# A change to a kernel

A Trainium2 kernel in Tile for eight cores. Each change is traced through the code before it is run; then its result is given, and at the end why.

## The inputs

From the reference program:

~~~python
kernel_name = 'mk_vit_tower_cls_d1_tok_img1024_r4_543267'
~~~

The reference program's inputs, by name, type and shape, before any split over the cores:

~~~text
x: bfloat16 [32, 3, 96, 96]
cls_tok: bfloat16 [1, 1, 256]
L0_tok_cls_token: bfloat16 [1, 1, 256]
L0_tok_cls_pos_embedding: bfloat16 [1, 1, 256]
L0_tok_ln1_g: bfloat16 [768]
L0_tok_ln1_b: bfloat16 [768]
L0_tok_W: bfloat16 [768, 256]
L0_tok_bias: bfloat16 [256]
L0_tok_ln2_g: bfloat16 [256]
L0_tok_ln2_b: bfloat16 [256]
L0_attn_W: bfloat16 [768, 256]
L0_attn_b: bfloat16 [768]
L0_ffn_centroids: bfloat16 [8, 256]
L0_ffn_ln_g: bfloat16 [8, 256]
L0_ffn_ln_b: bfloat16 [8, 256]
L0_ffn_w1: bfloat16 [8, 1024, 256]
L0_ffn_b1: bfloat16 [8, 1024]
L0_ffn_w2: bfloat16 [8, 256, 1024]
L0_ffn_b2: bfloat16 [8, 256]
~~~

## The kernel

This version passes the check below.

~~~python
import numpy as np
import ml_dtypes
from concourse import mybir
import concourse.bass as bass
BF = mybir.dt.bfloat16
F32 = mybir.dt.float32
FR = mybir.dt.float32r
F16 = mybir.dt.float16
OP = mybir.AluOpType
ACTF = mybir.ActivationFunctionType
AX = mybir.AxisListType
G8 = [list(range(8))]
CORES = ("core_a", "core_b", "hbm")
EPS = 1e-5
CAP = 48
NB = CAP // 16
T = 38
def input_shard_spec():
    return {
        "x": (CORES, None, None, None),
        "L0_ffn_ln_g": (CORES, None),
        "L0_ffn_ln_b": (CORES, None),
        "L0_ffn_w1": (CORES, None, None),
        "L0_ffn_b1": (CORES, None),
        "L0_ffn_w2": (CORES, None, None),
    }
def _consts():
    pos = np.arange(36)
    hy, wx = pos // 6, pos % 6
    omega = (1.0 / np.float32(10000.0) ** (np.arange(64, dtype=np.float32) / np.float32(63))).astype(np.float32)
    xx = wx[:, None].astype(np.float32) * omega[None]
    yy = hy[:, None].astype(np.float32) * omega[None]
    pe36 = np.concatenate([np.sin(xx), np.cos(xx), np.sin(yy), np.cos(yy)], 1)
    pe = np.zeros((128, 256), np.float32)
    t_of = np.arange(128) % 64
    i_of = np.arange(128) // 64
    valid = t_of < T
    for i in range(2):
        pe[64 * i + 2:64 * i + 38] = pe36
    nd = np.zeros((2, 128), np.float32)
    for b in range(2):
        nd[b] = valid & ((t_of >= 2) | ((b == 0) & (i_of == 0)))
    dup = lambda b, p: t_of[p] < 2 and not (b == 0 and i_of[p] == 0)
    L = np.zeros((3, 128, 128), np.float32)
    for li, (bs, bd) in enumerate(((0, 0), (0, 1), (1, 1))):
        for p in range(128):
            if not valid[p]:
                continue
            if dup(bd, p):
                if t_of[p] == 1 and bs == 0:
                    L[li, 0, p] = 1.0
                continue
            for q in range(128):
                if nd[bs, q] and (bs < bd or q < p):
                    L[li, q, p] = 1.0
    mask = np.zeros((128, T), np.float32)
    maskt = np.zeros((128, T), np.float32)
    delta = np.zeros((128, T), np.float32)
    s_of = np.arange(T)
    for p in range(128):
        t = t_of[p]
        if t < T:
            mask[p] = np.where(s_of > t, -1e30, 0.0)
            maskt[p] = np.where(t > s_of, -1e30, 0.0)
            delta[p, t] = 1.0
    bones = (i_of[:, None] == i_of[None, :]).astype(np.float32)
    ind = np.zeros((128, 384), np.float32)
    patch = (t_of >= 2) & valid
    ind[0, 128:256] = patch
    ind[1, 256:384] = patch
    ind[2, 256:384] = t_of == 0
    ind[3, 256:384] = t_of == 1
    ind[4, 256:384] = t_of == 1
    pe_hi = pe.astype(ml_dtypes.bfloat16).astype(np.float32)
    pe_lo = pe - pe_hi
    row0 = np.zeros((128, 256), np.float32)
    row0[0, 0:128] = 1.0
    row0[0, 128:256] = ~valid
    e256 = np.tile(256.0 * np.arange(8), (128, 1))
    cb = np.concatenate([ind, pe_hi, pe_lo, row0, mask, maskt, delta, bones, L[0], L[1], L[2], nd[0][:, None], nd[1][:, None], e256], 1)
    kmask = np.zeros((128, 4), np.float32)
    for p in range(128):
        kmask[p, (p % 64) // 16] = 1.0
    cf = np.concatenate([kmask, (nd.T - 1.0) * 1e4, np.tile(np.arange(8.0), (128, 1)), np.eye(128)], 1)
    io = np.tile((256 * np.arange(8)[:, None] + np.arange(CAP)[None]).reshape(-1), (128, 1))
    return cb.astype(ml_dtypes.bfloat16), cf.astype(np.float32), io.astype(np.float16)
def kernel(tc, ins, outs):
    nc = tc.nc
    ET = mybir.EngineType
    with tc.sbuf_pool(name="sb", bufs=1) as pool, tc.psum_pool(name="ps", bufs=8) as pp:
        with tc.manual_schedule(engines={ET.PE, ET.DVE, ET.Activation}):
            _body(tc, nc, ins, outs, pool, pp)
def _body(tc, nc, ins, outs, pool, pp):
    ins = {k: v[(slice(None),) * len(v.shape)] for k, v in ins.items()}
    out = outs[0][:, :, :]
    cb_np, cf_np, io_np = _consts()
    cb_d = nc.inline_tensor(cb_np, name="cbf")
    cf_d = nc.inline_tensor(cf_np, name="cf32")
    io_d = nc.inline_tensor(io_np, name="cio")
    V, S, P, PE, Y = nc.vector, nc.scalar, nc.gpsimd, nc.tensor, nc.sync
    R2 = range(2)
    def sb(shape, dt, name):
        return pool.tile(shape, dt, name=name)
    def ps1(shape, dt, name):
        return pp.tile(shape, dt, name=name, tag="g")
    xt = sb([72, 16, 96], BF, "xt")
    xw = sb([72, 6, 16, 16], BF, "xw")
    idb = sb([128, 128], BF, "idb")
    W = sb([128, 2, 3, 256], BF, "W")
    NCB = cb_np.shape[1]
    cb = sb([128, NCB], BF, "cb")
    cf = sb([128, cf_np.shape[1]], F32, "cf")
    io = sb([128, 8 * CAP], F16, "io")
    wq = sb([128, 6, 256], BF, "wq")
    w1 = sb([128, 8, 256], BF, "w1")
    w2 = sb([128, 2, 1024], BF, "w2")
    gb1 = sb([128, 2, 2, 3], BF, "gb1")
    vec = sb([5, 256], BF, "vec")
    b2t = sb([8, 256], BF, "b2t")
    tbias = sb([1, 256], BF, "tbias")
    rows = sb([128, 768], BF, "rows")
    cen = sb([8, 256], BF, "cen")
    fgb = sb([128, 2, 2], BF, "fgb")
    fb1 = sb([128, 8], BF, "fb1")
    zb = sb([128, 512], BF, "zb")
    onesr = sb([128, 128], FR, "onesr")
    xT = sb([128, 6, 4, 64], FR, "xT")
    xsq = sb([128, 6, 4, 64], FR, "xsq")
    gW = sb([128, 6, 258], FR, "gW")
    V.memset(zb[:], 0.0)
    P.memset(idb[:], 0.0)
    P.affine_select(out=idb[:], in_=idb[:], compare_op=OP.not_equal, fill=1.0, base=0, pattern=[[-1, 128]], channel_multiplier=1)
    V.memset(rows[:], 0.0)
    Y.dma_start(out=xt[:], in_=ins["x"].rearrange("b c (h p) w -> (b c h) p w", p=16))
    S.dma_start(out=gb1[:, 0], in_=ins["L0_tok_ln1_g"].rearrange("(a q c) -> q a c", a=2, c=3))
    Y.dma_start(out=W[:], in_=ins["L0_tok_W"].rearrange("(a q c) d -> q a c d", a=2, c=3))
    S.dma_start(out=gb1[:, 1], in_=ins["L0_tok_ln1_b"].rearrange("(a q c) -> q a c", a=2, c=3))
    S.dma_start(out=tbias[:], in_=ins["L0_tok_bias"].unsqueeze(0))
    S.preload_act_table_set("natural_log_exp_and_others")
    Y.dma_start(out=cb[:], in_=cb_d[:, :])
    for j, (nm_, ap) in enumerate((("L0_tok_ln2_g", None), ("L0_tok_ln2_b", None), ("cls_tok", 0), ("L0_tok_cls_token", 0), ("L0_tok_cls_pos_embedding", 0))):
        P.dma_start(out=vec[j:j + 1], in_=ins[nm_].unsqueeze(0) if ap is None else ins[nm_][0])
    Y.dma_start(out=wq[:], in_=ins["L0_attn_W"].rearrange("(n p) c -> p n c", p=128))
    Y.dma_start(out=rows[0:1, 0:768], in_=ins["L0_attn_b"].unsqueeze(0))
    Y.dma_start(out=cf[:], in_=cf_d[:, :])
    Y.dma_start(out=fgb[:, 0, :], in_=ins["L0_ffn_ln_g"][0].rearrange("(n p) -> p n", p=128))
    Y.dma_start(out=fgb[:, 1, :], in_=ins["L0_ffn_ln_b"][0].rearrange("(n p) -> p n", p=128))
    Y.dma_start(out=w1[:], in_=ins["L0_ffn_w1"][0].rearrange("(n p) d -> p n d", p=128))
    Y.dma_start(out=cen[:], in_=ins["L0_ffn_centroids"])
    Y.dma_start(out=w2[:], in_=ins["L0_ffn_w2"][0].rearrange("(n p) f -> p n f", p=128))
    Y.dma_start(out=io[:], in_=io_d[:, :])
    Y.dma_start(out=fb1[:], in_=ins["L0_ffn_b1"][0].rearrange("(n p) -> p n", p=128))
    Y.dma_start(out=b2t[:], in_=ins["L0_ffn_b2"])
    o = 0
    def cut(n):
        nonlocal o
        o += n
        return cb[:, o - n:o]
    ind = cut(384)[0:5]
    peh, pel = cut(256), cut(256)
    e0 = cut(128)
    inv0 = cut(128)
    mask, maskt, delta = cut(T), cut(T), cut(T)
    bones = cut(128)
    Lm = [cut(128) for _ in range(3)]
    ndc = [cut(1), cut(1)]
    e256 = cut(8)
    kmask = cf[:, 0:4]
    ndb = cf[:, 4:6]
    e8 = cf[:, 6:14]
    idf = cf[:, 14:142]
    xTp = xT[:].rearrange("p c b t -> p (c b) t")
    xsp = xsq[:].rearrange("p c b t -> p (c b) t")
    V.memset(xTp[:, :, 0:2].bitcast(F32), 0.0)
    V.memset(xTp[:, :, 38:64].bitcast(F32), 0.0)
    V.memset(xsp[:, :, 0:2].bitcast(F32), 0.0)
    V.memset(xsp[:, :, 38:64].bitcast(F32), 0.0)
    V.memset(onesr[:].bitcast(F32), 1.0)
    V.memset(gW[:, :, 256:258].bitcast(F32), 1.0)
    epst = sb([128, 2], F32, "epst")
    onesb = sb([1, 128], BF, "onesb")
    V.memset(onesb[:], 1.0)
    V.memset(epst[:, 0:1], EPS)
    V.memset(epst[:, 1:2], EPS * EPS)
    Vt = [sb([128, 16, 17], BF, f"Vt{b}") for b in R2]
    pat = sb([128, 16, 17], BF, "pat")
    P.memset(pat[:], 0.0)
    P.memset(pat[0:1, :, 16:17], 1.0)
    for b in R2:
        P.memset(Vt[b][:, :, 16:17], 1.0)
    wi = [0]
    def warm(n, on=None, w=128):
        src = zb[:, 0:w] if on is None else on
        d = ps1([128, src.shape[1]], F32, f"warm{wi[0]}")
        wi[0] += 1
        for _ in range(n):
            PE.matmul(d[:], lhsT=zb[:, 0:128], rhs=src, start=True, stop=True)
    def bits(t):
        return t[:].bitcast(BF).rearrange("p (n two) -> p n two", two=2)[:, :, 1]
    warm(26)
    xps = [ps1([128, 3, 4, 36], F32, f"xps{a}") for a in range(2)]
    xtv = xt[:].rearrange("q p (w z) -> q w p z", w=6)
    V.tensor_copy(xw[:, 0:3], xtv[:, 0:3])
    V.tensor_copy(xw[:, 3:6], xtv[:, 3:6])
    g1f = sb([128, 6], F32, "g1f")
    S.copy(g1f[:], gb1[:, 0].rearrange("p a c -> p (a c)"))
    Wv = W[:].rearrange("p a c d -> p (a c) d")
    b1f = gb1[:, 1].rearrange("p a c -> p (a c)")
    for a in range(2):
        for w in range(6):
            PE.matmul(xps[a][:, :, :, w::6].rearrange("p c b h -> p b c h"), lhsT=xw[:, w, a * 8:a * 8 + 8].rearrange("q p z -> q (p z)"),
                      rhs=idb[0:72, 0:72], start=True, stop=True)
        if a == 0:
            warm(2)
    ccp = ps1([128, 256], F32, "ccp")
    for k in range(6):
        PE.matmul(ccp[:], lhsT=b1f[:, k:k + 1].broadcast_to([128, 128]), rhs=Wv[:, k], start=(k == 0), stop=False)
    PE.matmul(ccp[:], lhsT=onesb[:], rhs=tbias[:], start=False, stop=True)
    def gwv(k):
        V.tensor_scalar(gW[:, k, 0:256], Wv[:, k], g1f[:, k:k + 1], None, OP.mult)
    def gws(k):
        S.activation(gW[:, k, 0:256], Wv[:, k], ACTF.Copy, scale=g1f[:, k:k + 1])
    def xte(k):
        V.tensor_copy(xT[:, 3 * k:3 * k + 3, :, 2:38], xps[k][:])
    def xse(k):
        S.activation(xsq[:, 3 * k:3 * k + 3, :, 2:38], xps[k][:], ACTF.Square)
    gwv(0), gwv(1), gwv(2), xte(0), xte(1)
    gws(3), gws(4), gws(5)
    cbs = sb([128, 256], F32, "cbs")
    xse(0)
    xse(1)
    S.copy(cbs[:], ccp[:])
    def rsq(dst, var, eps=None, scale=1.0, bias=0.0):
        S.activation(dst, var, ACTF.Ln, bias=epst[:, 0:1] if eps is None else eps, scale=scale)
        S.activation(dst, dst, ACTF.Exp, scale=-0.5, bias=bias)
    def each(shape, dt, name):
        return [sb(shape, dt, f"{name}{b}") for b in R2]
    F = [128, 256]
    C1 = [128, 1]
    nm, msq, var, r1, r2, ra = (each(C1, F32, n) for n in ("nm", "msq", "var", "r1", "r2", "ra"))
    epm = each(C1, F32, "epm")
    u, z, wg, h, att, h1 = (each(F, F32, n) for n in ("u", "z", "wg", "h", "att", "hh"))
    st = [[sb([128, 6], F32, f"st{s}{b}") for b in R2] for s in range(3)]
    mv = [[sb([128, 2], F32, f"mv{s}{b}") for b in R2] for s in range(2)]
    xs0 = each(F, BF, "xs0")
    xsT = each([128, 2, 128], BF, "xsT")
    q = each([128, 2, 128], BF, "q")
    k_ = each([128, 2, 128], BF, "k")
    km = each([128, 4, 2, 128], BF, "km")
    WT = sb([128, 2, 768], BF, "WT")
    wps = {}
    def pe_wt(c):
        wps[c] = ps1([128, 768], BF, f"wps{c}")
        for n in range(6):
            PE.transpose(wps[c][:, n * 128:(n + 1) * 128], wq[:, n, c * 128:(c + 1) * 128], idb[:])
    yps, xp, qp, kp, vp = {}, {}, {}, {}, {}
    qps = {}
    def xTb(t, k, b):
        return t[:, k, 2 * b:2 * b + 2].rearrange("p i t -> p (i t)")
    def pe_y(b):
        yps[b] = ps1([128, 258], F32, f"yps{b}")
        for k in range(6):
            PE.matmul(yps[b][:], lhsT=xTb(xT, k, b), rhs=gW[:, k], start=(k == 0), stop=(k == 5))
    def pe_q(b):
        qps[b] = ps1([128, 128], F32, f"qps{b}")
        for k in range(6):
            PE.matmul(qps[b][:], lhsT=xTb(xsq, k, b), rhs=onesr[:], start=(k == 0), stop=(k == 5))
    csp = ps1([128, 256], F32, "csp")
    csb = sb([128, 256], F32, "csb")
    yps[0] = ps1([128, 258], F32, "yps0")
    for k in range(3):
        PE.matmul(yps[0][:], lhsT=xTb(xT, k, 0), rhs=gW[:, k], start=(k == 0), stop=False)
    for j, k in enumerate((0, 3, 1, 4, 2, 5)):
        PE.matmul(csp[:], lhsT=onesr[:], rhs=gW[:, k, 0:256], start=(j == 0), stop=(j == 5))
    S.activation(csb[:], csp[:], ACTF.Copy, scale=-1.0 / 768)
    for k in range(3, 6):
        PE.matmul(yps[0][:], lhsT=xTb(xT, k, 0), rhs=gW[:, k], start=False, stop=(k == 5))
    pe_q(0)
    gbp = ps1([128, 2, 256], F32, "gbp")
    PE.matmul(gbp[:, 0], lhsT=ind[:, 128:256], rhs=vec[:], start=True, stop=True)
    PE.matmul(gbp[:, 1], lhsT=ind[:, 256:384], rhs=vec[:], start=True, stop=False)
    PE.matmul(gbp[:, 1], lhsT=idb[:], rhs=peh, start=False, stop=False)
    PE.matmul(gbp[:, 1], lhsT=idb[:], rhs=pel, start=False, stop=True)
    pe_y(1)
    pe_q(1)
    pe_wt(0)
    pe_wt(1)
    drep = sb([128, T, 8], BF, "drep")
    P.tensor_copy(drep[:], delta.unsqueeze(2).broadcast_to([128, T, 8]))
    fgf = sb([128, 2], F32, "fgf")
    P.tensor_copy(fgf[:], fgb[:, 0])
    fb1f = sb([128, 8], F32, "fb1f")
    cenm = sb([8, 1], F32, "cenm")
    cens = sb([8, 256], F32, "cens")
    cenc = sb([8, 256], F32, "cenc")
    w1u = sb([128, 2, 1024], BF, "w1u")
    w1T = sb([128, 2, 1024], BF, "w1T")
    w2T = sb([128, 8, 256], BF, "w2T")
    wp1, wp2 = {}, {}
    def pe_w1(c):
        wp1[c] = ps1([128, 1024], BF, f"w1p{c}")
        for n in range(8):
            PE.transpose(wp1[c][:, n * 128:(n + 1) * 128], w1[:, n, c * 128:(c + 1) * 128], idb[:])
    def pe_w2(hh):
        wp2[hh] = ps1([128, 4, 256], BF, f"w2p{hh}")
        for n in range(4):
            for c in range(2):
                PE.transpose(wp2[hh][:, n, c * 128:(c + 1) * 128], w2[:, c, (hh * 4 + n) * 128:(hh * 4 + n + 1) * 128], idb[:])
    def s_msq(b):
        S.activation(msq[b][:], yps[b][:, 256:257], ACTF.Square, scale=1.0 / 768)
    def v_nm(b):
        V.tensor_copy(nm[b][:], yps[b][:, 256:257])
    def v_var(b):
        V.tensor_scalar(epm[b][:], msq[b][:], -1.0, EPS, OP.mult, OP.add)
        V.scalar_tensor_tensor(var[b][:], qps[b][:, 0:1], 1.0 / 768, msq[b][:], OP.mult, OP.max)
    def v_u(b):
        V.scalar_tensor_tensor(u[b][:], csb[:], nm[b][:], yps[b][:, 0:256], OP.mult, OP.add)
    def r_ln1(b):
        rsq(r1[b][:], var[b][:], eps=epm[b][:])
    def v_z(b):
        V.scalar_tensor_tensor(z[b][:], u[b][:], r1[b][:], cbs[:], OP.mult, OP.add)
    def v_bs(s, b, t):
        V.bn_stats(st[s][b][:], t)
    def v_ba(s, b):
        V.bn_aggr(mv[s][b][:], st[s][b][:])
    def v_w(b):
        V.scalar_tensor_tensor(wg[b][:], z[b][:], mv[0][b][:, 0:1], GB[:, 0], OP.subtract, OP.mult)
    def v_h(b):
        V.scalar_tensor_tensor(h[b][:], wg[b][:], r2[b][:], GB[:, 1], OP.mult, OP.add)
    def v_xs0(b):
        V.tensor_scalar(xs0[b][:], h[b][:], mv[1][b][:, 0:1], ra[b][:], OP.subtract, OP.mult)
    def pe_xp(b):
        xp[b] = ps1([128, 2, 128], BF, f"xp{b}")
        for c in range(2):
            PE.transpose(xp[b][:, c], xs0[b][:, c * 128:(c + 1) * 128], idb[:])
    def ev_w1(eng, c, lo, hi):
        (V.tensor_copy if eng is V else S.copy)(w1u[:, c, lo:hi], wp1[c][:, lo:hi])
    def sc_w1(c):
        P.tensor_scalar(w1T[:, c], w1u[:, c], fgf[:, c:c + 1], None, OP.mult)
    GB = sb([128, 2, 256], F32, "GB")
    pe_w1(0)
    pe_w1(1)
    s_msq(0)
    v_nm(0)
    v_var(0)
    r_ln1(0)
    v_u(0)
    S.copy(GB[:], gbp[:])
    v_z(0)
    v_bs(0, 0, z[0][:])
    s_msq(1)
    v_nm(1)
    v_ba(0, 0)
    rsq(r2[0][:], mv[0][0][:, 1:2])
    v_w(0)
    warm(4, bits(wg[0]))
    v_var(1)
    r_ln1(1)
    v_u(1)
    v_h(0)
    S.copy(WT[:, 0], wps[0][:])
    v_z(1)
    warm(4, bits(z[1]))
    v_bs(1, 0, h[0][:])
    warm(4, bits(h[0]))
    v_bs(0, 1, z[1][:])
    v_ba(1, 0)
    rsq(ra[0][:], mv[1][0][:, 1:2])
    v_ba(0, 1)
    rsq(r2[1][:], mv[0][1][:, 1:2])
    v_w(1)
    warm(4, bits(wg[1]))
    v_xs0(0)
    pe_xp(0)
    S.copy(WT[:, 1], wps[1][:])
    v_h(1)
    S.copy(xsT[0][:], xp[0][:])
    v_bs(1, 1, h[1][:])
    v_ba(1, 1)
    rsq(ra[1][:], mv[1][1][:, 1:2])
    v_xs0(1)
    def pe_qk(b):
        kp[b] = ps1([128, 2, 128], F32, f"kp{b}")
        qp[b] = ps1([128, 2, 128], F32, f"qp{b}")
        for n in (2, 3, 0, 1):
            dst = (qp if n < 2 else kp)[b][:, n % 2]
            PE.matmul(dst, lhsT=rows[:, n * 128:(n + 1) * 128], rhs=e0, start=True, stop=False)
            for c in range(2):
                PE.matmul(dst, lhsT=WT[:, c, n * 128:(n + 1) * 128], rhs=xsT[b][:, c], start=False, stop=(c == 1))
    def pe_v(b):
        vp[b] = ps1([128, 256], F32, f"vp{b}")
        PE.matmul(vp[b][:], lhsT=e0, rhs=rows[:, 512:768], start=True, stop=False)
        for c in range(2):
            PE.matmul(vp[b][:], lhsT=xsT[b][:, c], rhs=WT[:, c, 512:768], start=False, stop=(c == 1))
    def s_Vt(b):
        S.copy(Vt[b][:, :, 0:16], vp[b][:].rearrange("p (h d) -> p h d", d=16))
    def v_km(b, v):
        V.tensor_scalar(km[b][:, v], k_[b][:], kmask[:, v:v + 1], None, OP.mult)
    def s_km(b):
        S.activation(km[b][:, 0], k_[b][:], ACTF.Copy, scale=kmask[:, 0:1])
    mrep = mask.unsqueeze(1).broadcast_to([128, 8, T])
    mtrep = maskt.unsqueeze(1).broadcast_to([128, 8, T])
    sps, stp, negm, Dm, PT = {}, {}, {}, {}, {}
    def pe_M(tab, b, r):
        t = tab[b, r] = ps1([128, 304], F32, f"{'s' if tab is sps else 't'}ps{b}{r}")
        PE.matmul(t[:], lhsT=idb[:], rhs=mrep if tab is sps else mtrep, start=True, stop=False, skip_group_check=True)
    def pe_S(b, r):
        rs = slice(64 * r, 64 * r + 64)
        t = sps[b, r]
        for hf in range(2):
            for i in range(2):
                os_ = slice(64 * i, 64 * i + 64)
                PE.matmul(t[os_, hf * 152:hf * 152 + 152], lhsT=q[b][rs, hf, os_], rhs=km[b][rs, :, hf, 64 * i:64 * i + T],
                          start=False, stop=(hf == 1), skip_group_check=True)
    def v_max(b, r):
        negm[b, r] = sb([128, 8], BF, f"negm{b}{r}")
        V.tensor_reduce(negm[b, r][:], sps[b, r][:].rearrange("p (a s) -> p a s", s=T), AX.X, OP.max, negate=True)
    def v_D(b, r):
        Dm[b, r] = sb([128, T, 8], BF, f"D{b}{r}")
        V.tensor_tensor(Dm[b, r][:], drep[:], negm[b, r][:].unsqueeze(1).broadcast_to([128, T, 8]), OP.mult)
    def pe_ST(b, r):
        rs = slice(64 * r, 64 * r + 64)
        t = stp[b, r]
        for hf in range(2):
            for i in range(2):
                os_ = slice(64 * i, 64 * i + 64)
                for v in range(4):
                    PE.matmul(t[os_, hf * 152 + v * T:hf * 152 + (v + 1) * T], lhsT=km[b][rs, v, hf, os_], rhs=q[b][rs, hf, 64 * i:64 * i + T],
                              start=False, stop=False, skip_group_check=True)
    def pe_D(b, r):
        t = stp[b, r]
        PE.matmul(t[:], lhsT=bones, rhs=Dm[b, r][:].rearrange("p t a -> p a t"), start=False, stop=True, skip_group_check=True)
    def s_exp(b, r):
        t = stp[b, r]
        PT[b, r] = sb([128, 8, T], BF, f"PT{b}{r}")
        S.activation(PT[b, r][:].rearrange("p a t -> p (a t)"), t[:], ACTF.Exp, scale=0.25)
    ops = {}
    def pe_AV(b, rr=(0, 1)):
        if -1 in rr:
            ops[b] = ps1([128, 272], F32, f"op{b}")
            PE.matmul(ops[b][:], lhsT=inv0, rhs=pat[:].rearrange("p h d -> p (h d)"), start=True, stop=False, skip_group_check=True)
        op = ops[b]
        for r in rr:
            for i in range(2 if r >= 0 else 0):
                ks = slice(64 * i, 64 * i + T)
                for rem in range(8):
                    hf, v = divmod(rem, 4)
                    hd = hf * 8 + r * 4 + v
                    PE.matmul(op[ks, hd * 17:hd * 17 + 17], lhsT=PT[b, r][ks, rem], rhs=Vt[b][ks, hd], start=False, stop=True, skip_group_check=True)
    rc = each([128, 16], F32, "rc")
    def v_att(b, j):
        oi = ops[b][:].rearrange("p (h d) -> p h d", d=17)
        if j == 0:
            V.reciprocal(rc[b][:], oi[:, :, 16])
        elif j == 1:
            V.tensor_tensor(att[b][:].rearrange("p (h d) -> p h d", d=16), oi[:, :, 0:16], rc[b][:].unsqueeze(2).broadcast_to([128, 16, 16]), OP.mult)
        else:
            (P if b == 0 else V).tensor_tensor(h1[b][:], h[b][:], att[b][:], OP.add)
    cT = sb([128, 2, 8], F32, "cT")
    def pe_cent():
        for c in range(2):
            PE.transpose(cTp[:, c], cenc[:, c * 128:(c + 1) * 128], idf[0:8, 0:8])
    pe_qk(0)
    S.copy(k_[0][:], kp[0][:])
    S.copy(q[0][:], qp[0][:])
    pe_M(sps, 0, 0), pe_M(sps, 0, 1)
    pe_xp(1)
    for v in (1, 2):
        v_km(0, v)
    V.tensor_copy(xsT[1][:], xp[1][:])
    v_km(0, 3)
    s_km(0)
    pe_v(0)
    s_Vt(0)
    pe_M(sps, 1, 0), pe_M(sps, 1, 1)
    pe_S(0, 0)
    pe_S(0, 1)
    ev_w1(S, 0, 0, 1024)
    sc_w1(0)
    v_max(0, 0)
    v_max(0, 1)
    pe_qk(1)
    S.copy(k_[1][:], kp[1][:])
    S.copy(q[1][:], qp[1][:])
    s_km(1)
    for v in (1, 2, 3):
        v_km(1, v)
    v_D(0, 0)
    v_D(0, 1)
    pe_M(stp, 0, 0), pe_M(stp, 0, 1)
    pe_ST(0, 0)
    pe_ST(0, 1)
    pe_v(1)
    s_Vt(1)
    S.activation(cens[:], cen[:], ACTF.Copy, scale=-1.0 / 256, accum_out=cenm[:])
    P.tensor_scalar(cenc[:], cen[:], cenm[:], None, OP.add)
    pe_S(1, 0)
    pe_S(1, 1)
    pe_D(0, 0)
    s_exp(0, 0)
    pe_D(0, 1)
    s_exp(0, 1)
    v_max(1, 0)
    v_max(1, 1)
    v_D(1, 0)
    v_D(1, 1)
    pe_M(stp, 1, 0), pe_M(stp, 1, 1)
    pe_ST(1, 0)
    pe_ST(1, 1)
    pe_AV(0, (-1,))
    pe_D(1, 0)
    s_exp(1, 0)
    pe_D(1, 1)
    s_exp(1, 1)
    pe_AV(0, (0, 1))
    v_att(0, 0)
    v_att(0, 1)
    pe_AV(1, (-1, 0))
    pe_AV(1, (1,))
    v_att(0, 2)
    v_att(1, 0)
    v_att(1, 1)
    cTp = ps1([128, 2, 8], F32, "cTp")
    pe_cent()
    V.tensor_copy(cT[:], cTp[:])
    S.activation(w1T[:, 1], wp1[1][:], ACTF.Copy, scale=fgf[:, 1:2])
    ev_w1(S, 1, 0, 1024)
    warm(3, w=512)
    mx8 = sb([128, 2, 8], F32, "mx8")
    mx = mx8[:, :, 0]
    ix8 = sb([128, 2, 8], mybir.dt.uint32, "ix8")
    lv = sb([128, 2, 2], F32, "lv")
    s2 = sb([128, 2], F32, "s2")
    slot = sb([128, 2], F32, "slot")
    hT = each([128, 2, 128], F32, "hT")
    ge = each([128, 8], F32, "ge")
    t1 = each([128, 8], F32, "tt")
    m2 = each(C1, F32, "mm")
    ns2 = each(C1, F32, "ns2")
    oh = each([128, 8], BF, "oh")
    Pm = each([128, 8 * CAP], BF, "Pm")
    xn = each(F, BF, "xn")
    base = each(F, F32, "base")
    hp, rawp, posp = {}, {}, {}
    def pe_hT(b):
        hp[b] = ps1([128, 2, 128], F32, f"hp{b}")
        for c in range(2):
            PE.transpose(hp[b][:, c], h1[b][:, c * 128:(c + 1) * 128], idf)
        S.copy(hT[b][:], hp[b][:])
    def pe_raw(b):
        rawp[b] = ps1([128, 8], F32, f"rawp{b}")
        for c in range(2):
            PE.matmul(rawp[b][:], lhsT=hT[b][:, c], rhs=cT[:, c], start=(c == 0), stop=(c == 1))
    def v_bn3(b):
        V.bn_stats(st[2][b][:], h1[b][:])
    def v_lv(b):
        V.bn_aggr(lv[:, b], st[2][b][:])
    def v_oh(b, j):
        if j == 0:
            V.max(mx8[:, b], rawp[b][:])
        elif j == 1:
            V.max_index(ix8[:, b], mx8[:, b], rawp[b][:])
        else:
            V.tensor_tensor(oh[b][:], e8, ix8[:, b, 0:1].broadcast_to([128, 8]), OP.is_equal)
    def pe_pos(b):
        posp[b] = ps1([128, 8], F32, f"posp{b}")
        PE.matmul(posp[b][:], lhsT=idb[:], rhs=e256, start=True, stop=False)
        if b == 1:
            PE.matmul(posp[b][:], lhsT=Lm[1], rhs=oh[0][:], start=False, stop=False)
        PE.matmul(posp[b][:], lhsT=Lm[2 * b], rhs=oh[b][:], start=False, stop=True)
    def v_slot(b, j):
        if j == 0:
            V.tensor_tensor_reduce(out=t1[b][:], in0=oh[b][:], in1=posp[b][:], scale=1.0, scalar=0.0, op0=OP.mult, op1=OP.add, accum_out=slot[:, b:b + 1])
        else:
            V.tensor_scalar(Pm[b][:], io[:], slot[:, b:b + 1], None, OP.is_equal)
    def pe_b1():
        b1p = ps1([128, 8], F32, "b1p")
        for f in range(8):
            for c in range(2):
                PE.matmul(b1p[:, f:f + 1], lhsT=w1u[:, c, f * 128:(f + 1) * 128], rhs=fgb[:, 1, c:c + 1], start=(c == 0), stop=(c == 1))
        return b1p
    def s_rs2():
        S.activation(s2[:], lv[:, :, 1], ACTF.Ln, bias=epst[:, 1:2], scale=1.0 + EPS)
        for b in R2:
            S.activation(s2[:, b:b + 1], s2[:, b:b + 1], ACTF.Exp, scale=-0.5, bias=ndb[:, b:b + 1])
    def v_ns2(b):
        V.scalar_tensor_tensor(ns2[b][:], lv[:, b, 0:1], -1.0, s2[:, b:b + 1], OP.mult, OP.mult)
    def s_xn(b):
        S.activation(xn[b][:], h1[b][:], ACTF.Identity, scale=s2[:, b:b + 1], bias=ns2[b][:])
    dp = {}
    pe_hT(0)
    v_att(1, 2)
    v_bn3(1)
    v_bn3(0)
    v_lv(1)
    v_lv(0)
    pe_hT(1)
    warm(1, w=512)
    pe_raw(0)
    pe_raw(1)
    s_rs2()
    v_oh(0, 0)
    v_oh(0, 1)
    v_ns2(0)
    v_oh(1, 0)
    v_ns2(1)
    v_oh(1, 1)
    v_oh(0, 2)
    v_oh(1, 2)
    warm(1, w=256)
    pe_pos(0)
    pe_pos(1)
    s_xn(0)
    s_xn(1)
    v_slot(0, 0)
    v_slot(1, 0)
    v_slot(0, 1)
    v_slot(1, 1)
    cntp = ps1([128, 8], F32, "cntp")
    PE.matmul(cntp[:], lhsT=ndc[0].broadcast_to([128, 128]), rhs=oh[0][:], start=True, stop=False)
    PE.matmul(cntp[:], lhsT=ndc[1].broadcast_to([128, 128]), rhs=oh[1][:], start=False, stop=True)
    pe_w2(0)
    S.copy(w2T[:, 0:4], wp2[0][:])
    cmx = sb([128, 1], F32, "cmx")
    send = [sb([128, 8, CAP], BF, "send0"), sb([128, 8, CAP + 2], BF, "send1")]
    V.tensor_reduce(cmx[:], cntp[:], AX.X, OP.max)
    V.tensor_copy(send[1][:, :, CAP:CAP + 2], cmx[:].unsqueeze(2).broadcast_to([128, 8, 2]))
    for c in R2:
        dp[c] = ps1([128, 8 * CAP], F32, f"dp{c}")
        for b in R2:
            PE.matmul(dp[c][:], lhsT=xn[b][:, c * 128:(c + 1) * 128], rhs=Pm[b][:], start=(b == 0), stop=(b == 1))
    b1p = pe_b1()
    recv = [sb([128, 8, CAP], BF, "recv0"), sb([128, 8, CAP + 2], BF, "recv1")]
    ysend = [sb([128, 256], BF, f"ysend{k}") for k in range(NB)]
    yr = [sb([128, 256], BF, f"yr{k}") for k in range(NB)]
    fin = each([128, 8, 256], BF, "fin")
    mine = each(F, BF, "mine")
    def extra(r):
        pmx, sx = [], sb([128, 2], F32, f"x{r}slot")
        V.tensor_scalar(sx[:], slot[:], float(-CAP * r), None, OP.add)
        for b in R2:
            pmx.append(sb([128, 8 * CAP], BF, f"x{r}Pm{b}"))
            V.tensor_scalar(pmx[b][:], io[:], sx[:, b:b + 1], None, OP.is_equal)
        sendx = sb([128, 8, 2 * CAP], BF, f"x{r}send")
        recvx = sb([128, 8, 2 * CAP], BF, f"x{r}recv")
        for c in R2:
            dpx = ps1([128, 8 * CAP], F32, f"x{r}dp{c}")
            for b in R2:
                PE.matmul(dpx[:], lhsT=xn[b][:, c * 128:(c + 1) * 128], rhs=pmx[b][:], start=(b == 0), stop=(b == 1))
            V.tensor_copy(sendx[:, :, c * CAP:(c + 1) * CAP], dpx[:].rearrange("p (e j) -> p e j", j=CAP))
        with tc.collective(replica_groups=G8, shared_outs=[recvx[:]], sems=1) as cc:
            n = cc.remote_dma_broadcast_einops(recvx[:], sendx[:], remote_sem=cc.sems[0], rearrange="R p S f -> S p R f")
            cc.wait_inc(cc.sems[0], n, acquire=[recvx[:]])
        hidx = sb([128, 8, 8 * CAP], BF, f"x{r}hid")
        for f in range(8):
            fpx = ps1([128, 8 * CAP], F32, f"x{r}fp{f}")
            for c in R2:
                PE.matmul(fpx[:], lhsT=w1T[:, c, f * 128:(f + 1) * 128], rhs=recvx[:, :, c * CAP:(c + 1) * CAP], start=(c == 0), stop=(c == 1))
            V.tensor_scalar(hidx[:, f], fpx[:], fb1f[:, f:f + 1], 0.0, OP.add, OP.max)
        ysx = sb([128, NB, 256], BF, f"x{r}ys")
        yrx = sb([128, NB, 256], BF, f"x{r}yr")
        for k in range(NB):
            ypx = ps1([128, 256], F32, f"x{r}yp{k}")
            for f in range(8):
                PE.matmul(ypx[:], lhsT=hidx[:, f].rearrange("p (q k) -> p k q", k=NB)[:, k], rhs=w2T[:, f], start=(f == 0), stop=(f == 7))
            V.tensor_copy(ysx[:, k], ypx[:])
        with tc.collective(replica_groups=G8, shared_outs=[yrx[:]], sems=1) as cc:
            n = cc.remote_dma_broadcast_einops(yrx[:], ysx[:], remote_sem=cc.sems[0], rearrange="R (S a) k d -> S (R a) k d")
            cc.wait_inc(cc.sems[0], n, acquire=[yrx[:]])
        for b in R2:
            ptx = ps1([128, NB, 128], BF, f"x{r}pt{b}")
            for k in range(NB):
                PE.transpose(ptx[:, k], pmx[b][:].rearrange("p (q k) -> p k q", k=NB)[:, k], idb[:])
            pmtx = sb([128, NB, 128], BF, f"x{r}pmt{b}")
            V.tensor_copy(pmtx[:], ptx[:])
            fox = ps1([128, 256], F32, f"x{r}fo{b}")
            for k in range(NB):
                PE.matmul(fox[:], lhsT=pmtx[:, k], rhs=yrx[:, k], start=(k == 0), stop=(k == NB - 1))
            V.scalar_tensor_tensor(mine[b][:], fox[:], alpha[:, b:b + 1], mine[b][:], OP.mult, OP.add)
    with tc.collective(replica_groups=G8, shared_outs=[recv[0][:], recv[1][:]] + [t[:] for t in yr] + [t[:] for t in fin], sems=6 + NB) as cc:
        sems = cc.sems
        for c in range(2):
            dst = send[c][:, :, 0:CAP]
            src = dp[c][:].rearrange("p (e j) -> p e j", j=CAP)
            if c == 0:
                V.tensor_copy(dst, src)
            else:
                S.copy(dst, src)
        nr = [cc.remote_dma_broadcast_einops(recv[c][:], send[c][:], remote_sem=sems[0 if c == 0 else 5 + NB], rearrange="R p S f -> S p R f") for c in R2]
        for c in R2:
            cc.wait_inc(sems[0 if c == 0 else 5 + NB], nr[c], acquire=[recv[c][:]])
        flag = sb([1, 1], mybir.dt.int32, "flag")
        r3 = sb([128, 2], F32, "r3")
        alpha = sb([128, 2], F32, "alpha")
        nr3 = sb([128, 2], F32, "nr3")
        def tail(f):
            if f == 0:
                rsq(r3[:], lv[:, :, 1])
            elif f == 2:
                V.tensor_tensor(alpha[:], mx, r3[:], OP.mult)
                V.tensor_scalar(alpha[:], alpha[:], -80.0, None, OP.max)
                V.scalar_tensor_tensor(nr3[:], lv[:, :, 0], -1.0, r3[:], OP.mult, OP.mult)
                V.tensor_scalar(r3[:], r3[:], 1.0, None, OP.add)
            elif f == 3:
                S.activation(alpha[:], alpha[:], ACTF.Exp, scale=-1.0)
            elif f == 4:
                V.tensor_scalar(alpha[:], alpha[:], 1.0, None, OP.add)
                V.reciprocal(alpha[:], alpha[:])
            elif f == 7:
                S.copy(PmT[:], ptp[:])
        V.tensor_tensor(fb1f[:], b1p[:], fb1[:], OP.add)
        pe_w2(1)
        S.copy(w2T[:, 4:8], wp2[1][:])
        ptp = ps1([128, 2, NB, 128], BF, "ptp")
        for b in R2:
            for k in range(NB):
                PE.transpose(ptp[:, b, k], Pm[b][:].rearrange("p (q k) -> p k q", k=NB)[:, k], idb[:])
        PmT = sb([128, 2, NB, 128], BF, "PmT")
        ohp = ps1([8, 2, 128], BF, "ohp")
        for b in R2:
            PE.transpose(ohp[:, b], oh[b][:], idb[:])
        ohT = sb([8, 2, 128], BF, "ohT")
        V.tensor_copy(ohT[:], ohp[:])
        hid = sb([128, 8, 8, CAP], BF, "hid")
        yp = {}
        fps = {}
        def pe_w1f(f, c):
            if c == 0:
                fps[f] = ps1([128, 8 * CAP], F32, f"fp{f}")
            PE.matmul(fps[f][:], lhsT=w1T[:, c, f * 128:(f + 1) * 128], rhs=recv[c][:, :, 0:CAP], start=(c == 0), stop=(c == 1))
        def ev_f(f):
            hv = hid[:, f].rearrange("p r j -> p (r j)")
            if f % 2 == 0:
                V.tensor_scalar(hv, fps[f][:], fb1f[:, f:f + 1], 0.0, OP.add, OP.max)
            else:
                S.activation(hv, fps[f][:], ACTF.Relu, bias=fb1f[:, f:f + 1])
        def pe_y2(k, f):
            if f == 0:
                yp[k] = ps1([128, 256], F32, f"yp{k}")
            PE.matmul(yp[k][:], lhsT=hid[:, f].rearrange("p r j -> p (r j)").rearrange("p (q k) -> p k q", k=NB)[:, k], rhs=w2T[:, f], start=(f == 0), stop=(f == 7))
        nk = {}
        def send_y(k):
            (V.tensor_copy if k != 1 else S.copy)(ysend[k][:], yp[k][:])
            nk[k] = cc.remote_dma_broadcast_einops(yr[k][:], ysend[k][:], remote_sem=sems[5 + k], rearrange="R (S a) d -> S (R a) d")
        for f in (0, 1):
            pe_w1f(f, 0)
        for f in range(8):
            if f > 1:
                pe_w1f(f, 0)
            pe_w1f(f, 1)
            ev_f(f)
            tail(f)
            if f >= 3:
                pe_y2(0, f - 3)
        flagf = sb([1, 1], F32, "flagf")
        V.tensor_reduce(flagf[:], recv[1][0:1, :, CAP], AX.X, OP.max)
        V.tensor_copy(flag[:], flagf[:])
        for b in R2:
            S.activation(base[b][:], h1[b][:], ACTF.Identity, scale=r3[:, b:b + 1], bias=nr3[:, b:b + 1])
        for f in range(2):
            pe_y2(1, f)
        for f in range(5, 8):
            pe_y2(0, f)
        send_y(0)
        for f in range(2, 8):
            pe_y2(1, f)
        send_y(1)
        for f in range(8):
            pe_y2(2, f)
        send_y(2)
        ov_ = out.rearrange("(r b i) t d -> b i t r d", i=2, b=2)
        ns = []
        fo = [ps1([128, 256], F32, f"fo{b}") for b in R2]
        for b in R2:
            PE.matmul(fo[b][:], lhsT=ohT[:, b], rhs=b2t[:], start=True, stop=False)
        for k in range(NB):
            cc.wait_inc(sems[5 + k], nk[k], acquire=[yr[k][:]])
            for b in R2:
                PE.matmul(fo[b][:], lhsT=PmT[:, b, k], rhs=yr[k][:], start=False, stop=(k == NB - 1))
        for b in R2:
            V.scalar_tensor_tensor(mine[b][:], fo[b][:], alpha[:, b:b + 1], base[b][:], OP.mult, OP.add)
            for i in R2:
                sl = slice(64 * i, 64 * i + T)
                ns.append(cc.remote_dma_broadcast_einops(fin[b][sl], mine[b][sl], remote_sem=sems[1 + 2 * b + i], repeat="R p f -> S p R f"))
        for b in R2:
            for i in R2:
                cc.wait_inc(sems[1 + 2 * b + i], ns[2 * b + i], acquire=[fin[b][64 * i:64 * i + T]])
                Y.dma_start(out=ov_[b, i], in_=fin[b][64 * i:64 * i + T])
    cnt = nc.values_load(flag[0:1, 0:1], min_val=0, max_val=146)
    with tc.If(cnt > CAP):
        extra(1)
        with tc.If(cnt > 2 * CAP):
            extra(2)
            with tc.If(cnt > 3 * CAP):
                extra(3)
        fin2 = each([128, 8, 256], BF, "finx")
        for b in R2:
            with tc.collective(replica_groups=G8, shared_outs=[fin2[b][:]], sems=1) as cc:
                n = cc.remote_dma_broadcast_einops(fin2[b][:], mine[b][:], remote_sem=cc.sems[0], repeat="R p f -> S p R f")
                cc.wait_inc(cc.sems[0], n, acquire=[fin2[b][:]])
            for i in R2:
                Y.dma_start(out=ov_[b, i], in_=fin2[b][64 * i:64 * i + T])
~~~

## The check

Each version is built for the chip and then run in the instruction-level simulator with its race detector on. The run must end, and the outputs must be finite and agree with the reference within bounds. A version can fail by a data race, a semaphore race, a deadlock, NaN or inf, wrong values, a read of memory that it has not written, or a refusal by the build. The simulator fills memory that was never written with NaN and refuses most reads of bytes that still belong to an earlier tile. Tile gives a tile its slot at its first write; tiles of one tag take their slots in the order in which the code first writes them, while other ready work may be reordered; a deadlock over slots is found when the kernel is built.

## Change 1, to the kernel above

~~~diff
--- before.py
+++ after.py
@@ -213,9 +213,10 @@
         if a == 0:
             warm(2)
     ccp = ps1([128, 256], F32, "ccp")
-    for k in range(6):
-        PE.matmul(ccp[:], lhsT=b1f[:, k:k + 1].broadcast_to([128, 128]), rhs=Wv[:, k], start=(k == 0), stop=False)
-    PE.matmul(ccp[:], lhsT=onesb[:], rhs=tbias[:], start=False, stop=True)
+    def pe_cc(ks):
+        for k in ks:
+            PE.matmul(ccp[:], lhsT=b1f[:, k:k + 1].broadcast_to([128, 128]), rhs=Wv[:, k], start=(k == 0), stop=False)
+    pe_cc((0, 1))
     def gwv(k):
         V.tensor_scalar(gW[:, k, 0:256], Wv[:, k], g1f[:, k:k + 1], None, OP.mult)
     def gws(k):
@@ -224,12 +225,12 @@
         V.tensor_copy(xT[:, 3 * k:3 * k + 3, :, 2:38], xps[k][:])
     def xse(k):
         S.activation(xsq[:, 3 * k:3 * k + 3, :, 2:38], xps[k][:], ACTF.Square)
-    gwv(0), gwv(1), gwv(2), xte(0), xte(1)
+    P.tensor_scalar(gW[:, 2, 0:256], Wv[:, 2], g1f[:, 2:3], None, OP.mult)
+    gwv(0), gwv(1), xte(0), xte(1)
     gws(3), gws(4), gws(5)
     cbs = sb([128, 256], F32, "cbs")
     xse(0)
     xse(1)
-    S.copy(cbs[:], ccp[:])
     def rsq(dst, var, eps=None, scale=1.0, bias=0.0):
         S.activation(dst, var, ACTF.Ln, bias=epst[:, 0:1] if eps is None else eps, scale=scale)
         S.activation(dst, dst, ACTF.Exp, scale=-0.5, bias=bias)
@@ -267,15 +268,13 @@
             PE.matmul(qps[b][:], lhsT=xTb(xsq, k, b), rhs=onesr[:], start=(k == 0), stop=(k == 5))
     csp = ps1([128, 256], F32, "csp")
     csb = sb([128, 256], F32, "csb")
-    yps[0] = ps1([128, 258], F32, "yps0")
-    for k in range(3):
-        PE.matmul(yps[0][:], lhsT=xTb(xT, k, 0), rhs=gW[:, k], start=(k == 0), stop=False)
     for j, k in enumerate((0, 3, 1, 4, 2, 5)):
         PE.matmul(csp[:], lhsT=onesr[:], rhs=gW[:, k, 0:256], start=(j == 0), stop=(j == 5))
     S.activation(csb[:], csp[:], ACTF.Copy, scale=-1.0 / 768)
-    for k in range(3, 6):
-        PE.matmul(yps[0][:], lhsT=xTb(xT, k, 0), rhs=gW[:, k], start=False, stop=(k == 5))
+    pe_y(0)
     pe_q(0)
+    pe_cc((2, 3, 4, 5))
+    PE.matmul(ccp[:], lhsT=onesb[:], rhs=tbias[:], start=False, stop=True)
     gbp = ps1([128, 2, 256], F32, "gbp")
     PE.matmul(gbp[:, 0], lhsT=ind[:, 128:256], rhs=vec[:], start=True, stop=True)
     PE.matmul(gbp[:, 1], lhsT=ind[:, 256:384], rhs=vec[:], start=True, stop=False)
@@ -283,8 +282,12 @@
     PE.matmul(gbp[:, 1], lhsT=idb[:], rhs=pel, start=False, stop=True)
     pe_y(1)
     pe_q(1)
+    mrp = ps1([1, 128], F32, "mrp")
+    for k in range(6):
+        PE.matmul(mrp[:], lhsT=onesr[:, 0:1], rhs=xTb(xT, k, 1), start=(k == 0), stop=(k == 5))
+    csr = sb([1, 256], FR, "csr")
+    mrs = sb([1, 128], FR, "mrs")
     pe_wt(0)
-    pe_wt(1)
     drep = sb([128, T, 8], BF, "drep")
     P.tensor_copy(drep[:], delta.unsqueeze(2).broadcast_to([128, T, 8]))
     fgf = sb([128, 2], F32, "fgf")
@@ -318,7 +321,7 @@
     def r_ln1(b):
         rsq(r1[b][:], var[b][:], eps=epm[b][:])
     def v_z(b):
-        V.scalar_tensor_tensor(z[b][:], u[b][:], r1[b][:], cbs[:], OP.mult, OP.add)
+        V.scalar_tensor_tensor(z[b][:], u[0][:] if b == 0 else yps[1][:, 0:256], r1[b][:], cbs[:], OP.mult, OP.add)
     def v_bs(s, b, t):
         V.bn_stats(st[s][b][:], t)
     def v_ba(s, b):
@@ -338,41 +341,44 @@
     def sc_w1(c):
         P.tensor_scalar(w1T[:, c], w1u[:, c], fgf[:, c:c + 1], None, OP.mult)
     GB = sb([128, 2, 256], F32, "GB")
-    pe_w1(0)
-    pe_w1(1)
     s_msq(0)
     v_nm(0)
     v_var(0)
     r_ln1(0)
+    S.copy(cbs[:], ccp[:])
     v_u(0)
     S.copy(GB[:], gbp[:])
+    S.activation(csr[:], csp[0:1, :], ACTF.Copy, scale=-1.0 / 768)
     v_z(0)
     v_bs(0, 0, z[0][:])
     s_msq(1)
-    v_nm(1)
+    S.copy(mrs[:], mrp[:])
+    PE.matmul(yps[1][:, 0:256], lhsT=mrs[:], rhs=csr[:], start=False, stop=True, skip_group_check=True)
+    pe_wt(1)
+    pe_w1(0)
+    pe_w1(1)
     v_ba(0, 0)
     rsq(r2[0][:], mv[0][0][:, 1:2])
     v_w(0)
-    warm(4, bits(wg[0]))
+    warm(2, bits(wg[0]))
     v_var(1)
     r_ln1(1)
-    v_u(1)
     v_h(0)
     S.copy(WT[:, 0], wps[0][:])
+    S.copy(WT[:, 1], wps[1][:])
     v_z(1)
-    warm(4, bits(z[1]))
+    warm(2, bits(z[1]))
     v_bs(1, 0, h[0][:])
-    warm(4, bits(h[0]))
+    warm(2, bits(h[0]))
     v_bs(0, 1, z[1][:])
     v_ba(1, 0)
     rsq(ra[0][:], mv[1][0][:, 1:2])
     v_ba(0, 1)
     rsq(r2[1][:], mv[0][1][:, 1:2])
     v_w(1)
-    warm(4, bits(wg[1]))
+    warm(2, bits(wg[1]))
     v_xs0(0)
     pe_xp(0)
-    S.copy(WT[:, 1], wps[1][:])
     v_h(1)
     S.copy(xsT[0][:], xp[0][:])
     v_bs(1, 1, h[1][:])
~~~

### Trace

1. Hunks in order.
 - ccp: the six-matmul loop becomes `pe_cc(ks)`, called with (0, 1). The bias matmul moves away.
 - gW: column group 2 moves from DVE to GpSimd. `S.copy(cbs[:], ccp[:])` is removed here.
 - PE order: csp first, then `pe_y(0)`, `pe_q(0)`, `pe_cc((2, 3, 4, 5))`, bias. The hand-split yps0 loop is gone.
 - New PSUM tile mrp [1,128], new SBUF tiles csr [1,256] and mrs [1,128] in FR. `pe_wt(1)` leaves this place.
 - `v_z` reads u[0] for b=0 and yps[1] for b=1.
 - Middle block: cbs copy, csr, mrs, one more matmul onto yps1, `pe_wt(1)` and `pe_w1` moved down; `v_nm(1)` and `v_u(1)` removed; warm counts 4 to 2; the WT[:,1] copy earlier.

2. Does the split ccp group still add up? Trip k=0 has start=True, k=1 start=False; csp, yps0 and qps0 then run in other tiles; k=2..5 have start=False, and the bias closes with stop=True. A start clears bits only in its own 2 KiB bank on the quadrants written, as the Trainium skill's PSUM page states, and each "g" tile has its own bank. ccp remains live, so nothing else starts in it. Seven contributions as before.

3. Who writes cbs before it is read? `S.copy(cbs[:], ccp[:])` now stands after `r_ln1(0)`, and the first reader, `v_z(0)`, stands after it. ccp's last matmul precedes both in the text. ACT stops for nothing later on PE. Ordered.

4. GpSimd writes `gW[:, 2, 0:256]` from Wv (BF, SBUF) with scalar g1f (F32, SBUF). No PSUM operand is involved. The output is FR, which DVE and ACT also write in this tile; the Trainium skill does not state a GpSimd limit on it. g1f is written by `S.copy(g1f[:], ...)` before. The ones columns 256:258 come from the DVE memset and are disjoint. Readers csp, yps0 and yps1 are traced later, so the RAW edge exists.

5. Is yps0 complete? `pe_y(0)` allocates [128,258] and runs k=0..5, start at 0, stop at 5: the same six products. `v_u(0)` still uses csb, nm[0] and yps0.

6. Algebra for b=1. Before: u = csb*nm + yps, with csb = -csp/768 and nm = yps[:,256], the row sum over 768 features. Now mrp[0,m] sums onesr[:,0:1] against xT over p and k=0..5, which is that same row sum for token m. csr = -csp[0]/768; every row of csp is equal because onesr is all ones. The matmul with lhsT mrs [1,128] and rhs csr [1,256] gives out[m,d] = rowsum[m]*(-colsum[d]/768). That is csb*nm exactly, up to FR rounding of a small mean term. Pad tokens have xT = 0, so zero is added.

7. Does that late matmul accumulate or overwrite? `pe_y(1)` wrote columns 0:258 with start at k=0, so the bits are set on every quadrant. Setting stop has no effect on the bits. No start in that bank follows, because yps1 stays live until `v_z(1)`. So start=False adds on 0:256, and column 256 is untouched. `skip_group_check=True` covers the reopened group.

8. Bank collision on yps1: ACT reads column 256 in `s_msq(1)` while PE may write. The write needs mrs, which ACT copies after `s_msq(1)` on a strict FIFO, and Tile serialises same-bank accesses of two engines. With `v_nm(1)` removed, DVE reads yps1 only in `v_z(1)`, traced after the matmul. Closed by the tracked edge.

9. Removed writers: nm[1] was read only by `v_u(1)`, and u[1] only by `v_z(1)`. `v_var(1)` uses msq[1] and qps[1]; r1[1] comes from var and epm. No orphan reader; two tiles simply never get written.

10. Operand legality. `v_z(1)`: in0 in PSUM, r1 a pointer scalar, in1 cbs in SBUF, so one PSUM tensor input. csr and mrs are ACT reads of PSUM into SBUF FR. The mrp matmul is FR by FR with a one-column stationary operand and 128 moving columns; the correction is FR by FR with K=1. The Trainium skill gives no minimum for either with float32r. The output widths, 128 and 256, fit one bank. This stays the least covered item.

11. PSUM slots, in first-write order: warm0, xps0, warm1, xps1, ccp, csp, yps0, qps0 fill eight. gbp, yps1, qps1 and mrp take the places of warm0, warm1, xps0 and xps1, which `xte` and `xse` release without PE's help. Live now: ccp, csp, yps0, qps0, gbp, yps1, qps1, mrp, eight. wps0 is a ninth. Does its wait close a cycle? qps0 is freed by `v_var(0)`, which needs yps0 and qps0 only; ccp by the cbs copy after `r_ln1(0)`. Neither needs PE past `pe_wt(0)`. PE resumes.

12. Next on PE is the correction, needing csr and mrs. ACT reaches them through cbs, GB (gbp, already written), csr (csp, written), `s_msq(1)` and mrp (written before `pe_wt(0)`). No ACT step there waits on wps0. Then wps1, w1p0 and w1p1 need three places: ccp, csp, yps0, qps0, gbp and mrp are freed by then or by work on DVE/ACT with no later PE input. Live after: yps1, qps1, wps0, wps1, w1p0, w1p1, leaving two.

13. Later warms: the wg[0] warm needs v_w(0), behind GB and r2[0] only. The z[1] warm needs `v_z(1)`, which needs the correction, earlier on PE. `S.copy(WT[:, 1], wps[1][:])` follows `r_ln1(1)` and needs `pe_wt(1)`, earlier on PE than any warm. xp0 and kp0 then find both wps tiles free sooner than before; w1p0 and w1p1 live as long as they did.

14. csp has a second reader, the csr copy, on ACT like the first; its release waits for both. csr and mrs grow SBUF by 1.5 KiB per partition, which is small.

15. Weighing: no ordering, value or slot fault was found. The riskiest access is the late accumulate onto yps1, closed by the bits left set in its own bank and by `s_msq(1)` before mrs on ACT. What remains is a builder rule on float32r with one stationary column or K=1, which no printed line shows. The forecast is a pass, with build refusal as the main alternative.

Verdict before the run: it passes the check (chance of passing: 82 in 100).

### Result

The version passed the check.

## Why change 1 passed

A near version read memory that it had not written, or went out of bounds:

~~~text
concourse.bass_interp.WorkerFailure: Worker process crashed during simulation: 1 (exit code 1), 2 (exit code 1), 3 (exit code 1), 4 (exit code 1), 5 (exit code 1), 6 (exit code 1), 7 (exit code 1), 8 (exit code 1)
Worker 1 raised RuntimeError: Attempt to read data for sbuf tensor mrs_336 (id: 83) accessed memory that's uninitialized
(The other workers' errors are in this exception's `raised`, and on stderr.)
~~~

From that version to this one:

~~~diff
--- before.py
+++ after.py
@@ -289,6 +289,4 @@
     mrs = sb([1, 128], FR, "mrs")
     pe_wt(0)
-    PE.matmul(yps[1][:, 0:256], lhsT=mrs[:], rhs=csr[:], start=False, stop=True, skip_group_check=True)
-    pe_wt(1)
     drep = sb([128, T, 8], BF, "drep")
     P.tensor_copy(drep[:], delta.unsqueeze(2).broadcast_to([128, T, 8]))
@@ -344,6 +342,4 @@
         P.tensor_scalar(w1T[:, c], w1u[:, c], fgf[:, c:c + 1], None, OP.mult)
     GB = sb([128, 2, 256], F32, "GB")
-    pe_w1(0)
-    pe_w1(1)
     s_msq(0)
     v_nm(0)
@@ -358,4 +354,8 @@
     s_msq(1)
     S.copy(mrs[:], mrp[:])
+    PE.matmul(yps[1][:, 0:256], lhsT=mrs[:], rhs=csr[:], start=False, stop=True, skip_group_check=True)
+    pe_wt(1)
+    pe_w1(0)
+    pe_w1(1)
     v_ba(0, 0)
     rsq(r2[0][:], mv[0][0][:, 1:2])
~~~

The riskiest point is the rank-one correction that replaces `v_u(1)`: `PE.matmul(yps[1][:, 0:256], lhsT=mrs[:], rhs=csr[:], start=False, stop=True, skip_group_check=True)`. Its operands are written only by `S.activation(csr[:], csp[0:1, :], ACTF.Copy, scale=-1.0 / 768)` and `S.copy(mrs[:], mrp[:])`. In this version both lines are traced before the matmul, so Tile, which tracks read-after-write dependencies from the access history, makes PE wait for ACT.

In the near version the same matmul stood right after `pe_wt(0)`, before either writer. A read traced ahead of its first write has no producer to wait for, and the run stopped with "sbuf tensor mrs_336 (id: 83) accessed memory that's uninitialized". The message names mrs; csr was in the same position, but the message does not report it. The deciding rule is Tile's dependency tracking in code order, and the message agrees with it.

The sum itself holds: `pe_y(1)` left the written bits of columns 0 to 257 set, no later start falls in that live bank, and a matmul without first_mm adds where the bit is set, as the Trainium skill's PSUM page says. `v_z(1)` is traced after the matmul. The simulator pass does not settle the chip (not run).

The trace in hindsight. The forecast was right. Step 12 came nearest to the deciding point: it walks ACT to csr and mrs ahead of the correction, but does not quote that both copies stand above the matmul in the text, which is the fact the near version lacked. Step 7 correctly settles accumulation.

Step 13 has two false phrases. The first is "w1p0 and w1p1 live as long as they did". Their first writes now come after the correction instead of before `s_msq(0)`, so they start later and live a shorter stretch of the code. The second is that `v_w(0)` stands "behind GB and r2[0] only": it reads z[0], mv[0][0] and GB, while on DVE r2[0] is first read by `v_h(0)`. Neither affects the verdict, since z[0], mv[0][0] and GB need nothing later on PE.

Recounted and right: seven ccp contributions, eight tiles before gbp, six live after w1p1, 1.5 KiB added. Step 10's open doubt about float32r with one stationary column or K=1, and step 4's about GpSimd writing FR, are settled for build and simulator only.

To carry over. When a matmul is added whose SBUF operands are new tiles, find the line that writes each operand and check that it is traced before the matmul; Tile orders a read only after writes already traced.
